# A change to a kernel

A Trainium2 kernel in raw Bass. Each change is traced through the code before it is run; then its result is given, and at the end why.

## The inputs

From the reference program:

~~~python
kernel_name = 'mk_conv_seq_d2_conv_nchw256_r2_6fe9de'
~~~

The reference program's inputs, by name, type and shape:

~~~text
x: float32 [8, 128, 32, 32]
L0_conv_norm_w: float32 [128]
L0_conv_norm_b: float32 [128]
L0_conv_wq: float32 [128, 128]
L0_conv_bq: float32 [128]
L0_conv_wk: float32 [128, 128]
L0_conv_bk: float32 [128]
L0_conv_wv: float32 [128, 128]
L0_conv_bv: float32 [128]
L0_conv_wp: float32 [128, 128]
L0_conv_bp: float32 [128]
L1_conv_w1: float32 [49, 32]
L1_conv_b1: float32 [32]
L1_conv_w2: float32 [32, 3]
L1_conv_b2: float32 [3]
L1_conv_wr: float32 [128, 128]
~~~

## The kernel

This version passes the check below. Parts that the changes do not touch are left out, as marked.

~~~python
from contextlib import ExitStack
import numpy as np
import concourse.bass as bass
from concourse import mybir
F32 = mybir.dt.float32
F32R = mybir.dt.float32r
ALU = mybir.AluOpType
ACT = mybir.ActivationFunctionType
AX = mybir.AxisListType
B, C, SIDE = 8, 128, 32
N = SIDE * SIDE
P = 128
HALF = 512
TILES = N // P
GROUPS = 16
GN_EPS = 1e-6
SCALE = float(C) ** -0.5
# ... lines 18 to 41 left out
T_END = T_COS + N
# ... lines 43 to 64 left out
def shape_tables():
# ... lines 66 to 74 left out
    for a in range(-r, r + 1):
# ... lines 76 to 79 left out
        o.append(z.T @ (dft.conj().T @ wrapped @ dft) @ z)
# ... lines 81 to 102 left out
    for c in range(2):
        for hl in range(16):
            for a in range(NZ):
                for q in range(NZ):
                    v = z[16 * c + hl, a]
                    syn[hl * NZ + q, T_PR + c * P + a * NZ + q] = v
                    for half in (0, LO):
                        syn[half + a * NZ + q, T_EX + c * CH + hl * NZ + q] = -v
    for third in (0, K_MID, K_LO):
        syn[third:third + NF, T_COS:T_COS + N] = \
# ... lines 113 to 126 left out
    for i, (a, b) in enumerate(taps):
# ... lines 128 to 137 left out
def attention_filter_kernel(nc, x, norm_w, norm_b, wq, bq, wk, bk, wv, bv, wp, bp, w1, b1, w2, b2,
                            wr, xt, ana, syn, gam, misc, out):
    x_v = x.rearrange("b c h w -> b c (h w)")
    out_v = out.rearrange("b c h w -> c b (h w)")
    with ExitStack() as ctx:
        def sb(name, shape, dt=F32):
            return ctx.enter_context(nc.sbuf_tensor(name, shape, dt))
        def sem(name):
            return ctx.enter_context(nc.semaphore(name))
        X = sb("X", [P, B * N])
        T = sb("T", [P, N])
        XTF = sb("XTF", [P, N])
        HNH, HNL = sb("HNH", [P, N], F32R), sb("HNL", [P, N], F32R)
        QH, QL = sb("QH", [P, N], F32R), sb("QL", [P, N], F32R)
        KH, KL = sb("KH", [P, N], F32R), sb("KL", [P, N], F32R)
        VH, VL = sb("VH", [P, TILES, P], F32R), sb("VL", [P, TILES, P], F32R)
        E = sb("E", [P, 4 * N])
        ETH = sb("ETH", [P, 2 * TILES * HALF], F32R)
        ETL = sb("ETL", [P, 2 * TILES * HALF], F32R)
        XTH, XTL = sb("XTH", [P, TILES, P], F32R), sb("XTL", [P, TILES, P], F32R)
        R = sb("R", [P, B * UR])
        ANH, ANL = sb("ANH", [P, UW], F32R), sb("ANL", [P, UW], F32R)
        MISC = sb("MISC", [P, M_END])
        WRAW = E[:, 0:5 * P].rearrange("p (i c) -> p i c", i=5)
        WT = E[:, 5 * P:9 * P].rearrange("p (i c) -> p i c", i=4)
        WPT = E[:, 9 * P:10 * P]
        WH, WL = sb("WH", [P, 4, P], F32R), sb("WL", [P, 4, P], F32R)
        VEC = sb("VEC", [P, 6])
# ... lines 166 to 171 stand in the diff
        GA, GB = sb("GA", [P, 1]), sb("GB", [P, 1])
        GAO = sb("GAO", [P, 1])
        MINUS_HALF, ONE = sb("MINUS_HALF", [P, 1]), sb("ONE", [P, 1])
        UNUSED = sb("UNUSED", [P, 1])
        NMX, RS, RI = sb("NMX", [P, 2]), sb("RS", [P, 4]), sb("RI", [P, 4])
        W1, B1, W2 = sb("W1", [NK, HID]), sb("B1", [HID, 1]), sb("W2", [HID, 3])
        B2 = sb("B2", [NK, 3])
        C25, W1S, HIDV = sb("C25", [NF, B]), sb("W1S", [NF, HID]), sb("HIDV", [HID, B])
        ML = sb("ML", [NK, ML_END, B])
        FR = R[:, :].rearrange("p (b u) -> p b u", b=B)[:, :, UO + 2 * CH:UO + UA]
        K = sb("K", [NK, B])
        K3 = sb("K3", [K_ROWS, 2 * B], F32R)
        PS = ctx.enter_context(nc.psum_tensor("PS", [P, 8 * HALF], F32))
        eye = MISC[:, M_EYE:M_EYE + P]
        avg = MISC[:, M_AVG:M_AVG + P]
        QI, KI, VI, RI_ = 0, 1, 2, 3
        def s_bank(t):
            return PS[:, (t % 2) * N:(t % 2 + 1) * N]
        def bank(i, n=HALF, parts=P):
            return PS[0:parts, i * HALF:i * HALF + n]
# ... lines 192 to 197 stand in the diff
        def carve(n):
            a = at[0]
            at[0] += n
            return ETH[:, a:a + n], ETL[:, a:a + n]
        SYH, SYL = carve(T_END)
# ... lines 203 to 205 left out
        VTH, VTL = carve(4 * P)
        GH, GL = carve(4 * CH)
        ZH, ZL = carve(N)
        KB = carve(P)[0]
# ... lines 210 to 215 stand in the diff
        G3S = T[0:NK, 7 * P:8 * P]
        GC = T[0:CH, 5 * P:5 * P + B * 4 * NZ]
# ... lines 218 to 224 stand in the diff
            p_s v_mx a_exp v_ri g_scl p_tr a_hi v_lo
            p_pv v_x1 g_x1 p_xt a_xh v_xl p_u a_ur
            v_m2 a_mag p_c25 v_c25 p_hid v_hid p_par v_ml v_n2 a_nr a_lam v_ex a_ex p_sum v_k
            p_k3 a_k3 v_k3 g_g3z a_gam g_gam p_g v_g a_sh v_syl
# ... lines 229 to 232 left out
        def passes(hi1, lo1, hi2, lo2):
            return ((hi1, hi2), (hi1, lo2), (lo1, hi2))
# ... lines 235 to 249 left out
        def is_later(n):
            return not isinstance(n, int) or n > 0
        @block.sync
        def _(sp):
# ... lines 254 to 256 left out
            sp.wait_ge(s["d_vec"], 16 * 6)
# ... lines 258 to 264 left out
            for b in range(1, B):
                sp.dma_start(X[:, b * N:(b + 1) * N], x_v[b]).then_inc(s["d_xs"], 16)
# ... lines 267 to 277 left out
            with sp.Fori(0, B - 1) as b:
                sp.wait_ge(s["v_o"], 2 * b + 2)
                sp.dma_start(out_v[:, bass.ds(b, 1), :], X[:, bass.ds(b * N, N)])\
                    .then_inc(s["d_out"], 16)
            for h in range(2):
                half = slice(h * HALF, (h + 1) * HALF)
                sp.wait_ge(s["v_o"], 2 * (B - 1) + h + 1)
                sp.dma_start(out_v[:, B - 1, half], X[:, (B - 1) * N + h * HALF:][:, 0:HALF])\
# ... lines 286 to 288 left out
        def _(pe):
            def mm(o, a, b_, start, stop):
                return pe.matmul(o, a, b_, start=start, stop=stop)
            pe.wait_ge(s["d_misc"], 16)
            def group_norm_mean(n, bk_):
                pe.wait_ge(s["v_st"], 3 * n + 3)
                mm(bank(bk_)[:, GN1_AT:GN1_AT + 1], avg, MV[:, 0:1], True, True)\
                    .then_inc(s["p_gn1"], 1)
            def group_norm_variance(n, bk_):
                pe.wait_ge(s["v_gn"], 6 * n + 2)
                mm(bank(bk_)[:, GN2_AT:GN2_AT + 1], avg, GD[:], True, True).then_inc(s["p_gn2"], 1)
            group_norm_mean(0, PV_BANK)
            pe.wait_ge(s["d_w"], 16 * 3)
            pe.wait_ge(s["d_w2"], 16 * 2)
            for slot, i in enumerate((0, 1, 3, 4)):
                ins = pe.transpose(bank(MISC_BANK)[:, slot * P:(slot + 1) * P], WRAW[:, i, :], eye)
            ins.then_inc(s["p_wt"], 1)
            group_norm_variance(0, PV_BANK)
            pe.wait_ge(s["v_wpt"], 1)
            pe.wait_ge(s["v_gn"], 3)
            pe.wait_ge(s["d_vec"], 16 * 6)
            mm(bank(PV_BANK)[:, 0:P], WRAW[:, 2, :], WPT, True, True)
# ... lines 311 to 323 stand in the diff
                                                      HNH[:, h * HALF:(h + 1) * HALF],
# ... lines 325 to 337 stand in the diff
                                 r[:, h * HALF:(h + 1) * HALF], n == 0, n == 2)
                ins.then_inc(s["p_s"], 1)
            def transposes(b, t):
                pe.wait_ge(s["g_scl"], TILES * b + t + 1)
                for k in range(2):
                    if is_later(b) or t > 0:
                        pe.wait_ge(s["v_lo"], 2 * (TILES * b + t) + k - 1)
                    for j in range(4):
                        c0 = (t % 4) * N + (4 * k + j) * P
                        ins = pe.transpose(bank(ET_BANK + k)[:, j * P:(j + 1) * P],
                                           E[:, c0:c0 + P], eye)
                    ins.then_inc(s["p_tr"], 1)
            def values(b, h, c, pv=PV_BANK):
                if c == 0:
                    pe.wait_ge(s["v_lo"], 16 * b + 8 * h + 8)
                    if pv == PV_BANK and (is_later(b) or h > 0):
# ... lines 354 to 358 left out
                for j in (2 * c, 2 * c + 1):
                    e0 = (h * TILES + j) * HALF
                    for n, (a, r) in enumerate(passes(VH[:, j, :], VL[:, j, :],
                                                      ETH[:, e0:e0 + HALF], ETL[:, e0:e0 + HALF])):
                        ins = mm(bank(pv), a, r, j == 0 and n == 0, j == TILES - 1 and n == 2)
# ... lines 364 to 367 left out
            def out_project(p, h, nxt):
                pe.wait_ge(s["v_ol"], 2 * p + h + 1)
                if h == 0:
                    if is_later(p):
                        pe.wait_ge(s["a_ur"], p + 1)
                else:
                    pe.wait_ge(s["v_xl"], 2 * p + 1)
                    if nxt:
                        pe.wait_ge(s["v_gn"], 6 * p + 15)
                d_ = slice(h * HALF, (h + 1) * HALF)
                for n, (a, r) in enumerate(passes(WH[:, VI, :], WL[:, VI, :],
                                                  HNH[:, d_], HNL[:, d_])):
                    ins = mm(bank(MISC_BANK), a, r, n == 0, n == 2)
                ins.then_inc(s["p_op"], 1)
            def x1_transposes(p, h):
                pe.wait_ge(s["v_x1"], 2 * p + h + 1)
                for j in range(4):
                    c0 = h * HALF + j * P
                    ins = pe.transpose(bank(MISC_BANK)[:, j * P:(j + 1) * P], T[:, c0:c0 + P], eye)
                ins.then_inc(s["p_xt"], 1)
            def features(t, o):
                start, width, at = ana_cols(t)
                cols = slice(start, start + width)
                for n, (a, r) in enumerate(passes(XTH[:, t, :], XTL[:, t, :],
# ... lines 392 to 395 left out
            def analysis(p):
                pe.wait_ge(s["v_xl"], 2 * p + 2)
                pe.wait_ge(s["g_al"], 1)
# ... lines 399 to 401 left out
            def rt(n):
                pe.wait_ge(s["g_rst"], 2 * n + 2)
                if is_later(n):
# ... lines 405 to 407 left out
                for i, c in enumerate((1, 2, 3, 0)):
# ... lines 409 to 411 left out
            def r3(n, after_mix=True):
# ... lines 413 to 417 left out
                for c in range(2):
                    w = slice(T_PR + c * P, T_PR + (c + 1) * P)
                    d_ = slice((2 + c) * P, (3 + c) * P)
                    for a, r in passes(SYH[0:CH, w], SYL[0:CH, w], RTH[0:CH, d_], RTL[0:CH, d_]):
                        ins = mm(bank(5)[:, 0:P], a, r, m == 0, m == 5)
                        m += 1
                ins.then_inc(s["p_r3"], 1)
            def v3(n):
                pe.wait_ge(s["a_r3"], n + 1)
                pe.wait_ge(s["v_g3s"], n + 1)
                mm(bank(5)[:, P:2 * P], G3S, R3S, True, True).then_inc(s["p_v3"], 1)
            def vt(n):
                pe.wait_ge(s["v_gl"], n + 1)
                for i in range(4):
                    d_ = slice(i * P, (i + 1) * P)
                    g = slice(i * CH, (i + 1) * CH)
                    jobs = list(passes(GH[0:CH, g], GL[0:CH, g], RTH[0:CH, d_], RTL[0:CH, d_]))
                    if i >= 2:
                        if i == 2:
                            pe.wait_ge(s["v_v3l"], n + 1)
                        w = slice(T_EX + (i - 2) * CH, T_EX + (i - 1) * CH)
                        jobs += [(SYH[:, w], V3), (SYL[0:NK, w], V3[0:NK, :])]
                    for m, (a, r) in enumerate(jobs):
                        ins = mm(bank(6)[0:CH, d_], a, r, m == 0, m == len(jobs) - 1)
                ins.then_inc(s["p_vt"], 1)
            def khat(n, h):
# ... lines 444 to 446 left out
                if is_later(n):
                    pe.wait_ge(s["a_kh2"], 2 * n + h - 1)
                w = slice(T_COS + h * HALF, T_COS + (h + 1) * HALF)
                mm(bank(2 + h), KB[0:K_ROWS, :], SYH[0:K_ROWS, w], True, True)\
                    .then_inc(s["p_kh"], 1)
            def z(b, h):
                pe.wait_ge(s["v_vtl"], b + 1)
                jobs = []
                d_ = slice((2 + h) * P, (3 + h) * P)
                for a, r in passes(VTH[0:CH, d_], VTL[0:CH, d_], SYH[0:CH, T_U2:T_U2 + HALF],
                                   SYL[0:CH, T_U2:T_U2 + HALF]):
                    jobs.append((bank(h), a, r))
                w = slice(T_U1 + h * 256, T_U1 + (h + 1) * 256)
                grid = bank(h).rearrange("c (h w) -> c h w", w=SIDE)
                for i in range(2):
                    d_ = slice(i * P, (i + 1) * P)
                    for a, r in passes(VTH[0:CH, d_], VTL[0:CH, d_], SYH[0:CH, w], SYL[0:CH, w]):
                        jobs.append((grid[:, :, 16 * i:16 * (i + 1)], a,
                                     r.rearrange("c (h w) -> c h w", w=16)))
                for m, (o, a, r) in enumerate(jobs):
                    ins = mm(o, a, r, m == 0, m == len(jobs) - 1)
                ins.then_inc(s["p_z"], 1)
            def mix(b, h, last=False):
# ... lines 470 to 473 left out
                if is_later(b):
                    pe.wait_ge(s["v_o"], 2 * b + h - 1)
                d_ = slice(h * HALF, (h + 1) * HALF)
                for m, (a, r) in enumerate(passes(WH[:, RI_, :], WL[:, RI_, :],
                                                  ZH[:, d_], ZL[:, d_])):
                    ins = mm(bank(MIX_BANK[h]), a, r, m == 0, m == 2)
                ins.then_inc(s["p_o"], 1)
# ... lines 481 to 489 stand in the diff
                        values(p, 0, 2)
                    if cur:
                        if t >= 2:
                            pe.wait_ge(s["a_exp"], TILES * b + t - 1)
# ... lines 494 to 504 left out
                            values(p, 1, 1, pv=pv)
                            x1_transposes(p, 0)
                        if t == 4:
                            values(p, 1, 2, pv=pv)
# ... lines 509 to 514 stand in the diff
                    if t == 4:
                        if prev:
                            pe.wait_ge(s["v_xl"], 2 * p + 1)
                        if cur:
                            group_norm_bias(b)
# ... lines 520 to 527 left out
                    if t == 6:
                        if prev:
                            out_project(p, 1, nxt)
                        if cur:
                            if not prev:
                                pe.wait_ge(s["v_w1s"], 1)
# ... lines 534 to 538 left out
                                features(k, o)
                        if prev:
                            x1_transposes(p, 1)
                        if cur:
                            values(b, 0, 1)
# ... lines 544 to 549 stand in the diff
                        project(b + 1, KI, "p_k", N)
                    if prev:
                        analysis(p)
                else:
                    pe.wait_ge(s["v_xl"], 2 * p + 2)
# ... lines 555 to 561 left out
            for b in range(B):
                ins = mm(A[0:NF, b:b + 1], R[:, b * UR + UO + 2 * CH + NF:b * UR + UO + UA],
# ... lines 564 to 566 left out
            mm(D[0:HID, 0:B], W1S[:], C25[:], True, True).then_inc(s["p_hid"], 1)
            pe.wait_ge(s["v_hid"], 1)
            for j in range(3):
                ins = mm(A[0:NK, 32 + j * B:32 + (j + 1) * B],
                         W2[:, j:j + 1].broadcast_to([HID, NK]), HIDV[:], True, True)
            ins.then_inc(s["p_par"], 1)
            def kernel_and_borders():
                pe.wait_ge(s["a_ex"], 1)
                mm(A[0:NK, 64:64 + B], MISC[0:NK, M_ONES:M_ONES + NK], ML[:, ML_K, :], True, True)\
                    .then_inc(s["p_sum"], 1)
                pe.wait_ge(s["v_k"], 1)
                for g, w in enumerate((M_SEL, M_SELT)):
                    ins = mm(A[0:K_ROWS, K3_AT + g * B:K3_AT + (g + 1) * B],
# ... lines 580 to 584 left out
                for i in range(2 * NZ):
                    ins = mm(bank(5)[0:CH, i * 2 * B:(i + 1) * 2 * B],
# ... lines 587 to 589 left out
                for i in range(NK):
                    ins = mm(bank(4)[0:NK, i * B:(i + 1) * B], GAM3R[:, i * NK:(i + 1) * NK],
# ... lines 592 to 601 left out
            def step(i, more):
                z(i, 0)
                if more:
                    r3(i + 1, after_mix=is_later(i))
# ... lines 606 to 610 left out
                    vt(i + 1)
                mix(i, 0, last=more == 0)
                if more > 1:
                    rt(i + 2)
                mix(i, 1, last=more == 0)
# ... lines 616 to 622 stand in the diff
                act.dma_start(VEC[:, i:i + 1], v.rearrange("(c a) -> c a", a=1))\
                    .then_inc(s["d_vec"], 16)
# ... lines 625 to 634 stand in the diff
            def value_hi(b, k, prev):
                act.wait_ge(s["d_xt"], 16 * b + 16)
                if prev and k == 0:
                    act.wait_ge(s["p_vf"], b)
                if prev and k == 1:
                    act.wait_ge(s["p_pv"], 2 * b)
                act.activation(VH[:, 4 * k:4 * k + 4, :], xt_half(k), ACT.Copy)\
                    .then_inc(s["a_vh"], 1)
            def out_hi(p, h, pv=PV_BANK):
                act.wait_ge(s["p_pv"], 2 * p + h + 1)
# ... lines 645 to 653 stand in the diff
            def project_hi(dst, base, bias, done, out_sem, b):
                for h in range(2):
                    act.wait_ge(s[done], 2 * b + h + 1)
# ... lines 657 to 662 stand in the diff
                               bias=NMX[:, t % 2:t % 2 + 1],
                               accum_out=RS[:, t % 4:t % 4 + 1]).then_inc(s["a_exp"], 1)
            def et_hi(b, t):
                h, i = t // 4, t % 4
                et = ETH[:, :].rearrange("p (h j n) -> p h j n", h=2, j=TILES)
                for k in range(2):
                    act.wait_ge(s["p_tr"], 2 * (TILES * b + t) + k + 1)
                    act.activation(et[:, h, 4 * k:4 * k + 4, i * P:(i + 1) * P],
                                   bank(ET_BANK + k).rearrange("p (j n) -> p j n", j=4),
                                   ACT.Copy).then_inc(s["a_hi"], 1)
            def misc_hi(dst, done, n, out_sem):
                act.wait_ge(s[done], n)
                act.activation(dst, bank(MISC_BANK).rearrange("p (j n) -> p j n", j=4), ACT.Copy)\
                    .then_inc(s[out_sem], 1)
            def k_hi(n):
                if is_later(n):
# ... lines 679 to 681 left out
                act.activation(KB[0:K_ROWS, :], K3[:, bass.ds(n, 1)].bitcast(F32)
                               .broadcast_to([K_ROWS, P]), ACT.Copy).then_inc(s["a_kbh"], 1)
            def g_hi(n):
                act.wait_ge(s["v_gf"], n + 1)
                if is_later(n):
                    act.wait_ge(s["p_vt"], n)
                act.activation(GH[0:CH, :], GF[0:CH, :], ACT.Copy).then_inc(s["a_gh"], 1)
            def khat_copy(n, h):
                act.wait_ge(s["p_kh"], 2 * n + h + 1)
                if is_later(n):
                    act.wait_ge(s["g_kx"], 2 * n + h - 1)
                act.activation(KHAT[:, h * HALF:(h + 1) * HALF], bank(2 + h), ACT.Copy)\
                    .then_inc(s["a_kh2"], 1)
            def copy(dst, src, done, n, out_sem):
                act.wait_ge(s[done], n)
                act.activation(dst, src, ACT.Copy).then_inc(s[out_sem], 1)
            def z_hi(b, h):
                d_ = slice(h * HALF, (h + 1) * HALF)
                copy(ZH[:, d_], ZF[:, d_], "v_z", 2 * b + h + 1, "a_zh")
# ... lines 701 to 707 left out
                copy(VTH[0:CH, :], bank(6, HALF, CH), "p_vt", n + 1, "a_vth")
            def image(b, cur, prev, nxt):
                p = b - 1
                if not cur:
# ... lines 712 to 720 stand in the diff
                        misc_hi(XTH[:, 0:4, :], "p_xt", 2 * p + 1, "a_xh")
                    if cur and t >= 2:
                        et_hi(b, t - 2)
                    if prev and t == 1:
# ... lines 725 to 728 left out
                    if t == 2 and not cur:
                        act.wait_ge(s["d_syn"], 32)
                        act.wait_ge(s["p_pv"], 2 * p + 1)
                        act.activation(SYH[:, 0:T_COS], SYF, ACT.Copy).then_inc(s["a_sh"], 1)
                        act.activation(SYH[:, T_COS:T_END], COSF[:], ACT.Copy)\
# ... lines 734 to 748 left out
                if nxt:
                    project_hi(QH, 0, BQS[:, 0:1], "p_q", "a_qh", b + 1)
                    project_hi(KH, N, VEC[:, 3:4], "p_k", "a_kh", b + 1)
                if prev:
                    act.wait_ge(s["p_u"], p + 1)
                    act.activation(R[:, bass.ds(p * UR, UR)],
                                   bank(MISC_BANK if cur else LAST_U_BANK, UR), ACT.Copy)\
# ... lines 756 to 764 left out
            act.activation(GAMR, GAMS, ACT.Copy).then_inc(s["a_gam"], 1)
            def roots():
# ... lines 767 to 769 left out
                act.activation(GAM3R, GAM3S, ACT.Copy).then_inc(s["a_gam"], 1)
            def first():
                roots()
                act.wait_ge(s["v_ex"], 1)
                act.activation(ML[:, ML_K, :], ML[:, ML_E, :], ACT.Exp, scale=-1.0)\
                    .then_inc(s["a_ex"], 1)
                act.wait_ge(s["p_k3"], 1)
                act.activation(K3[:], bank(6)[0:K_ROWS, K3_AT:K3_AT + 2 * B], ACT.Copy)\
# ... lines 778 to 805 left out
        def _(dve):
            TT, TS, STT = dve.tensor_tensor, dve.tensor_scalar, dve.scalar_tensor_tensor
            def stats(n):
                for h in range(2):
                    dve.bn_stats(STAT[:, 6 * h:6 * h + 6], X[:, bass.ds(n * N + h * HALF, HALF)])\
                        .then_inc(s["v_st"], 1)
                dve.wait_ge(s["v_st"], 3 * n + 2)
            def stats_end():
                dve.bn_aggr(MV[:], STAT[:]).then_inc(s["v_st"], 1)
            def group_norm_a(n, bk_):
                dve.wait_ge(s["p_gn1"], n + 1)
                TT(GM[:], bank(bk_)[:, GN1_AT:GN1_AT + 1], MV[:, 0:1], ALU.subtract)\
                    .then_inc(s["v_gn"], 1)
                dve.wait_ge(s["v_gn"], 6 * n + 1)
                TS(GD[:], GM[:], GM[:, 0:1], MV[:, 1:2], ALU.mult, ALU.add)\
                    .then_inc(s["v_gn"], 1)
            def group_norm_b(n, bk_):
                dve.wait_ge(s["p_gn2"], n + 1)
                TS(GS[:], bank(bk_)[:, GN2_AT:GN2_AT + 1], GN_EPS, None, ALU.add)\
                    .then_inc(s["v_gn"], 1)
            def group_norm_c(n):
                if is_later(n):
                    dve.wait_ge(s["v_gao"], n)
                    dve.wait_ge(s["p_bv"], n)
                dve.wait_ge(s["g_gn"], n + 1)
                TS(GA[:], GD[:], VEC[:, 0:1], None, ALU.mult).then_inc(s["v_gn"], 1)
                dve.wait_ge(s["v_gn"], 6 * n + 4)
                TS(GS[:], GM[:], MV[:, 0:1], GA[:, 0:1], ALU.add, ALU.mult)\
                    .then_inc(s["v_gn"], 1)
                dve.wait_ge(s["v_gn"], 6 * n + 5)
                TS(GB[:], GS[:], -1.0, VEC[:, 1:2], ALU.mult, ALU.add).then_inc(s["v_gn"], 1)
                dve.wait_ge(s["v_gn"], 6 * n + 6)
            def bias_of(n):
# ... lines 839 to 877 stand in the diff
                    dve.wait_ge(s[done], 2 * b + h + 1)
# ... lines 879 to 884 stand in the diff
                    .then_inc(s["v_mx"], 1)
            def row_sum(b, t):
                dve.wait_ge(s["a_exp"], TILES * b + t + 1)
                dve.reciprocal(RI[:, t % 4:t % 4 + 1], RS[:, t % 4:t % 4 + 1])\
                    .then_inc(s["v_ri"], 1)
            def et_lo(b, t):
                h, i = t // 4, t % 4
                etl, eth = (e[:, :].rearrange("p (h j n) -> p h j n", h=2, j=TILES)
                            for e in (ETL, ETH))
                for k in range(2):
                    dve.wait_ge(s["a_hi"], 2 * (TILES * b + t) + k + 1)
                    part = (slice(None), h, slice(4 * k, 4 * k + 4), slice(i * P, (i + 1) * P))
                    TT(etl[part], bank(ET_BANK + k).rearrange("p (j n) -> p j n", j=4),
                       eth[part].bitcast(F32), ALU.subtract).then_inc(s["v_lo"], 1)
            def misc_lo(lo, hi, done, n, out_sem):
                dve.wait_ge(s[done], n)
                TT(lo, bank(MISC_BANK).rearrange("p (j n) -> p j n", j=4), hi.bitcast(F32),
                   ALU.subtract).then_inc(s[out_sem], 1)
            def out_lo(p, h, pv=PV_BANK):
                d_ = slice(h * HALF, (h + 1) * HALF)
                dve.wait_ge(s["a_oh"], 2 * p + h + 1)
                STT(out=HNL[:, d_], in0=bank(pv), scalar=GAO[:, 0:1],
                    in1=HNH[:, d_].bitcast(F32), op0=ALU.mult, op1=ALU.subtract)\
                    .then_inc(s["v_ol"], 1)
            def residual(p, h):
# ... lines 910 to 912 left out
                STT(out=T[:, h * HALF:(h + 1) * HALF], in0=bank(MISC_BANK),
                    scalar=BV[:, bass.ds(p, 1)], in1=X[:, bass.ds(p * N + h * HALF, HALF)],
                    op0=ALU.add, op1=ALU.add).then_inc(s["v_x1"], 1)
            def lo(dst, full, hi, done, n, out_sem):
                dve.wait_ge(s[done], n)
                TT(dst, full, hi.bitcast(F32), ALU.subtract).then_inc(s[out_sem], 1)
            def g_full(n):
                if is_later(n):
                    dve.wait_ge(s["v_gl"], n)
                gc = GC[:, bass.ds(n * 4 * NZ, 4 * NZ)]
                TT(GF[0:CH, :].rearrange("p (c w q) -> p c w q", c=4, w=16),
                   gc.rearrange("p (c a q) -> p c a q", c=4, a=1).broadcast_to([CH, 4, 16, NZ]),
                   MISC[0:CH, M_MASK:M_MASK + 16].rearrange("p (c w q) -> p c w q", c=1, q=1)
                   .broadcast_to([CH, 4, 16, NZ]), ALU.mult).then_inc(s["v_gf"], 1)
            def g3_copy(n):
                if is_later(n):
# ... lines 929 to 941 left out
            def z_sum(b, h):
                d_ = slice(h * HALF, (h + 1) * HALF)
                dve.wait_ge(s["p_z"], 2 * b + h + 1)
                dve.wait_ge(s["g_kx"], 2 * b + h + 1)
                if is_later(b):
                    dve.wait_ge(s["g_zl"], 2 * b + h - 1)
                TT(ZF[:, d_], bank(h), KX[:, d_], ALU.add).then_inc(s["v_z"], 1)
            def z_lo_last(h):
                d_ = slice(h * HALF, (h + 1) * HALF)
                lo(ZL[:, d_], ZF[:, d_], ZH[:, d_], "a_zh", 2 * (B - 1) + h + 1, "v_zl")
            def result(b, h):
                dve.wait_ge(s["p_o"], 2 * b + h + 1)
                xs = X[:, bass.ds(b * N + h * HALF, HALF)]
                TT(xs, bank(MIX_BANK[h]), xs, ALU.add).then_inc(s["v_o"], 1)
# ... lines 956 to 963 stand in the diff
                        residual(p, 0)
                    if prev and t == 4:
                        misc_lo(XTL[:, 0:4, :], XTH[:, 0:4, :], "a_xh", 2 * p + 1, "v_xl")
                    if cur and t == 6:
                        if prev:
                            dve.wait_ge(s["v_ol"], 2 * b)
                        dve.tensor_copy(GAO[:], GA[:]).then_inc(s["v_gao"], 1)
                    if cur:
                        row_max(b, t)
                    if nxt and t == 6:
                        group_norm_c(b + 1)
# ... lines 975 to 978 left out
                    if nxt and t == 2:
                        dve.wait_ge(s["d_xs"], 16 * (B - 1))
                        stats(b + 1)
                    if nxt and t == 5:
                        group_norm_b(b + 1, MISC_BANK)
# ... lines 984 to 1003 left out
                    if not prev and t == 3:
                        dve.wait_ge(s["p_w1s"], 1)
                        dve.tensor_copy(W1S[:], bank(PV_BANK)[0:NF, W1S_AT:W1S_AT + HID])\
                            .then_inc(s["v_w1s"], 1)
                    if t == 2 and not cur:
                        dve.wait_ge(s["a_sh"], 2)
                        TT(SYL[:, 0:T_COS], SYF, SYH[:, 0:T_COS].bitcast(F32), ALU.subtract)\
                            .then_inc(s["v_syl"], 1)
                        mid = SYH[K_MID:K_LO, T_COS:T_END]
                        TT(mid, COSF[K_MID:K_LO, :], mid.bitcast(F32),
                           ALU.subtract).then_inc(s["v_syl"], 1)
# ... lines 1015 to 1018 left out
                if nxt:
                    project_lo(QL, QH, 0, BQS[:, 0:1], "a_qh", "v_ql", b + 1)
                    project_lo(KL, KH, N, VEC[:, 3:4], "a_kh", "v_kl", b + 1)
# ... lines 1022 to 1024 left out
            TT(FR, FR, FR, ALU.mult).then_inc(s["v_m2"], 1)
            dve.wait_ge(s["v_m2"], 1)
            TT(FR[:, :, 0:NF], FR[:, :, 0:NF], FR[:, :, NF:2 * NF], ALU.add)\
# ... lines 1028 to 1031 left out
            TS(HIDV[:], D[0:HID, 0:B], B1[:, 0:1], 0.0, ALU.add, ALU.max).then_inc(s["v_hid"], 1)
# ... lines 1033 to 1042 left out
            def params():
                dve.wait_ge(s["p_par"], 1)
                for j, row in enumerate((ML_P, ML_P + 1, ML_P2)):
                    small(TS(ML[:, row, :], A[0:NK, 32 + j * B:32 + (j + 1) * B], B2[:, j:j + 1],
                             None, ALU.add))
                settle()
            def mlp_kernel():
                small(STT(out=m(ML_ABS, 2), in0=m(ML_P, 2), scalar=-1.0, in1=m(ML_P, 2),
                          op0=ALU.mult, op1=ALU.max))
# ... lines 1052 to 1054 left out
                small(TS(m(ML_TINY), m(ML_BIG), 1e-36, None, ALU.is_lt))
                small(TS(m(ML_RB), m(ML_BIG), 1e-36, None, ALU.max))
# ... lines 1057 to 1059 left out
                small(TT(m(ML_S, 4), m(ML_P, 4), wide(ML_RB, 4), ALU.mult))
                settle()
                p1 = ML[:, ML_S + 1:ML_S + 4:2, :]
                small(TT(p1, p1, wide(ML_TINY, 2), ALU.add))
                settle()
                small(TT(m(ML_SQ, 2), m(ML_S, 2), m(ML_S, 2), ALU.mult))
                settle()
                TT(m(ML_N2), m(ML_SQ), m(ML_SQ + 1), ALU.add).then_inc(s["v_n2"], 1)
                small(TS(m(ML_GE), m(ML_S + 1), 0.0, None, ALU.is_lt))
                small(TS(m(ML_GE + 1), m(ML_S + 1), 0.0, None, ALU.is_ge))
                small(TS(m(ML_SGN), m(ML_S), 0.0, None, ALU.is_ge))
                settle()
                small(TS(m(ML_SGN), m(ML_SGN), 2.0, -1.0, ALU.mult, ALU.add))
                dve.wait_ge(s["a_nr"], 1)
                small(TT(m(ML_M), m(ML_A + 1), m(ML_NR), ALU.add))
                settle()
                small(TT(m(ML_D), m(ML_M), m(ML_A), ALU.subtract))
                small(TT(m(ML_NN), m(ML_M), m(ML_M), ALU.mult))
                settle()
                small(TT(m(ML_SC, 2), m(ML_GE, 2), wide(ML_D, 2), ALU.mult))
                small(TT(m(ML_NN), m(ML_NN), m(ML_SQ), ALU.add))
                settle()
                small(TT(m(ML_SC, 2), m(ML_SC, 2), wide(ML_A, 2), ALU.add))
                small(dve.reciprocal(m(ML_RN), m(ML_NN)))
                settle()
                small(TT(m(ML_SC), m(ML_SC), m(ML_SGN), ALU.mult))
                settle()
                x_, y_ = MISC[0:NK, M_XY:M_XY + 1], MISC[0:NK, M_XY + 1:M_XY + 2]
                small(TS(m(ML_UV, 2), m(ML_SC, 2), x_, None, ALU.mult))
                dve.wait_ge(s["a_lam"], 1)
                small(TS(m(ML_L2), m(ML_LAM), KEPS, None, ALU.add))
                settle()
                small(STT(out=m(ML_UV), in0=m(ML_SC + 1), scalar=y_, in1=m(ML_UV), op0=ALU.mult,
                          op1=ALU.subtract))
                small(STT(out=m(ML_UV + 1), in0=m(ML_SC), scalar=y_, in1=m(ML_UV + 1),
                          op0=ALU.mult, op1=ALU.add))
                small(dve.reciprocal(m(ML_L2), m(ML_L2)))
                settle()
                small(STT(out=m(ML_LAM, 2), in0=m(ML_LAM, 2), scalar=2.0, in1=m(ML_LAM, 2),
                          op0=ALU.mult, op1=ALU.mult))
                small(TT(m(ML_UV, 2), m(ML_UV, 2), m(ML_UV, 2), ALU.mult))
                settle()
                small(dve.reciprocal(m(ML_LAM, 2), m(ML_LAM, 2)))
                small(TT(m(ML_UV, 2), m(ML_UV, 2), wide(ML_RN, 2), ALU.mult))
                settle()
                small(TT(m(ML_UV, 2), m(ML_UV, 2), m(ML_LAM, 2), ALU.mult))
                settle()
                TT(m(ML_E), m(ML_UV), m(ML_UV + 1), ALU.add).then_inc(s["v_ex"], 1)
                dve.wait_ge(s["p_sum"], 1)
                small(TS(ML[:, ML_RS, :], A[0:NK, 64:64 + B], KEPS, None, ALU.add))
# ... lines 1110 to 1112 left out
                TT(K[:], ML[:, ML_K, :], ML[:, ML_RS, :], ALU.mult).then_inc(s["v_k"], 1)
# ... lines 1114 to 1166 left out
        def _(pool):
            TT = pool.tensor_tensor
            pool.memset(MINUS_HALF[:], -0.5).then_inc(s["g_one"], 1)
            pool.memset(ONE[:], 1.0).then_inc(s["g_one"], 1)
            pool.memset(UNUSED[:], 0.0).then_inc(s["g_zero"], 1)
            pool.memset(GAO[:], 1.0).then_inc(s["g_x1"], 1)
            pool.wait_ge(s["g_one"], 1)
            def rstd(n):
                pool.wait_ge(s["v_gn"], 6 * n + 3)
                TT(GD[:], GS[:], MINUS_HALF[:], ALU.pow).then_inc(s["g_gn"], 1)
            def hn_lo(b):
                pool.wait_ge(s["a_hh"], b + 2)
                for h in range(2):
                    d_ = slice(h * HALF, (h + 1) * HALF)
                    TT(HNL[:, d_], XTF[:, d_], HNH[:, d_].bitcast(F32), ALU.subtract)\
                        .then_inc(s["g_hl"], 1)
            def value_lo(b, k):
# ... lines 1184 to 1190 stand in the diff
                pool.wait_ge(s["v_ri"], TILES * b + t + 1)
                e = E[:, (t % 4) * N:(t % 4 + 1) * N]
                TT(e, e, RI[:, t % 4:t % 4 + 1].broadcast_to([P, N]), ALU.mult)\
                    .then_inc(s["g_scl"], 1)
            def keep_x1(p, h):
                pool.wait_ge(s["v_x1"], 2 * p + h + 1)
                pool.tensor_copy(X[:, bass.ds(p * N + h * HALF, HALF)],
                                 T[:, h * HALF:(h + 1) * HALF]).then_inc(s["g_x1"], 1)
            def rst(n):
                if is_later(n):
# ... lines 1201 to 1208 left out
            def k_x1(n, h):
                d_ = slice(h * HALF, (h + 1) * HALF)
                pool.wait_ge(s["a_kh2"], 2 * n + h + 1)
                if is_later(n):
                    pool.wait_ge(s["v_z"], 2 * n + h - 1)
                TT(KX[:, d_], KHAT[:, d_], X[:, bass.ds(n * N + h * HALF, HALF)], ALU.mult)\
                    .then_inc(s["g_kx"], 1)
            def z_lo(b, h):
                d_ = slice(h * HALF, (h + 1) * HALF)
                pool.wait_ge(s["a_zh"], 2 * b + h + 1)
                TT(ZL[:, d_], ZF[:, d_], ZH[:, d_].bitcast(F32), ALU.subtract)\
                    .then_inc(s["g_zl"], 1)
            def image(b, cur, prev, nxt):
                p = b - 1
                for t in range(TILES):
# ... lines 1224 to 1231 left out
                    if nxt and t == 5:
                        rstd(b + 1)
                    if cur:
                        scale(b, t)
# ... lines 1236 to 1243 left out
            for n, (full, part) in enumerate(((GAMS, GAMR), (GAM3S, GAM3R))):
# ... lines 1245 to 1250 left out
                TT(mid, full[K_MID:K_LO, :], mid.bitcast(F32), ALU.subtract)\
# ... lines 1252 to 1270 left out
def kernel(**inputs):
# ... lines 1272 to 1277 left out
    named = [(n, np.ascontiguousarray(inputs[n])) for n in _ORDER] \
        + [("xt", np.ascontiguousarray(tokens.reshape(B, P, N)))] + list(tables.items())
# ... lines 1280 to 1287 left out
~~~

## The check

Each version is built for the chip and then run in the instruction-level simulator with its race detector on. The run must end, and the outputs must be finite and agree with the reference within bounds. A version can fail by a data race, a semaphore race, a deadlock, NaN or inf, wrong values, a read of memory that it has not written, or a refusal by the build. The simulator fills memory that was never written with NaN and refuses most reads of bytes that still belong to an earlier tile.

## Change 1, to the kernel above

~~~diff
--- before.py
+++ after.py
@@ -166,6 +166,7 @@
         WVF = sb("WVF", [P, P])
         BQS, BVP = sb("BQS", [P, 1]), sb("BVP", [P, 1])
         BV = sb("BV", [P, B])
+        BQK0 = sb("BQK0", [P, 2])
         STAT = sb("STAT", [P, 12])
         MV = sb("MV", [P, 2])
         GM, GD, GS = sb("GM", [P, 1]), sb("GD", [P, 1]), sb("GS", [P, 1])
@@ -192,6 +193,7 @@
         ET_BANK, PV_BANK, MISC_BANK = 4, 6, 7
         K3_AT = 96
         GN1_AT, GN2_AT, GN3_AT, W1S_AT = 256, 288, 304, 320
+        BQK_AT = 384
         LAST_PV_BANK, LAST_U_BANK = 0, 1
         MIX_BANK = (5, 7)
         at = [0]
@@ -210,6 +212,7 @@
         GAM3R, GAMR = carve(NK * NK)
         GAM3R, GAMR = GAM3R[0:K_ROWS, :], GAMR[0:K_ROWS, 0:GAM]
         GAMS, GAM3S = E[0:K_ROWS, 0:GAM], E[0:K_ROWS, GAM:GAM + NK * NK]
+        W0H, W0L = (e[:, 0:2 * P].rearrange("p (i c) -> p i c", i=2) for e in (ETH, ETL))
         KHAT, KX, ZF, GF = E[:, 0:N], E[:, N:2 * N], E[:, 2 * N:3 * N], E[:, 3 * N:3 * N + 4 * CH]
         RST = T[:, 0:4 * P]
         R3S = T[0:NK, 4 * P:5 * P]
@@ -218,7 +221,7 @@
         G3C = E[0:NK, 3 * N + 4 * CH:3 * N + 4 * CH + B * NK]
         names = """
             d_x0 d_xs d_xt d_w d_w2 d_vec d_misc d_ana d_syn d_mlp d_gam d_out
-            g_one g_zero p_wt v_wpt v_wt p_bvp v_bvp v_bqs a_wh v_wl a_ah g_al p_w1s v_w1s a_root
+            d_x0b g_x0l v_wvf p_gb v_bq0 v_wl0 a_wh0 g_one g_zero p_wt v_wpt v_wt p_bvp v_bvp v_bqs a_wh v_wl a_ah g_al p_w1s v_w1s a_root
             v_st p_gn1 p_gn2 v_gn g_gn v_t a_hh v_hl g_hl
             p_q a_qh v_ql p_k a_kh v_kl p_vf a_vh g_vl
             a_oh v_ol p_op p_bv v_bv v_gao
@@ -311,13 +314,13 @@
             mm(bank(PV_BANK)[:, P:P + 1], WPT, VEC[:, 4:5], True, True).then_inc(s["p_bvp"], 1)
             def group_norm_bias(n):
                 pe.wait_ge(s["v_gn"], 6 * n + 6)
+                if not is_later(n):
+                    pe.wait_ge(s["v_wvf"], 1)
                 mm(bank(MISC_BANK)[:, GN3_AT:GN3_AT + 1], WVF[:], GB[:], True, True)\
                     .then_inc(s["p_bv"], 1)
             def project(of, w, done, base):
                 for h in range(2):
-                    if base == 0 and not is_later(of):
-                        pe.wait_ge(s["v_hl"], h + 1)
-                    elif base == 0:
+                    if base == 0:
                         pe.wait_ge(s["g_hl"], 2 * of + h - 1)
                     o = PS[:, base + h * HALF:base + (h + 1) * HALF]
                     for n, (a, r) in enumerate(passes(WH[:, w, :], WL[:, w, :],
@@ -325,13 +328,36 @@
                                                       HNL[:, h * HALF:(h + 1) * HALF])):
                         ins = mm(o, a, r, n == 0, n == 2)
                     ins.then_inc(s[done], 1)
+            def project_first(w, done, base, h):
+                bk_ = base + h * HALF
+                d_ = slice(h * HALF, (h + 1) * HALF)
+                pe.wait_ge(s["a_wh0"], 1)
+                pe.wait_ge(s["a_hh"], h + 1)
+                for n, (a, r) in enumerate(passes(W0H[:, w, :], W0L[:, w, :],
+                                                  HNH[:, d_], HNL[:, d_])):
+                    if n == 1:
+                        pe.wait_ge(s["g_x0l"], h + 1)
+                    if n == 2:
+                        pe.wait_ge(s["v_wl0"], w + 1)
+                    ins = mm(PS[:, bk_:bk_ + HALF], a, r, n == 0, n == 2)
+                ins.then_inc(s[done], 1)
+            def bias_first():
+                pe.wait_ge(s["v_gn"], 6)
+                for w in (QI, KI):
+                    ins = mm(bank(ET_BANK + 1)[:, BQK_AT + w:BQK_AT + w + 1], WT[:, w, :], GB[:],
+                             True, True)
+                ins.then_inc(s["p_gb"], 1)
             def scores(b, t):
                 q0 = slice(t * P, (t + 1) * P)
                 for n, (a, r) in enumerate(passes(QH[:, q0], QL[:, q0], KH, KL)):
-                    if t == 0 and n == 0:
+                    if t == 0 and n == 0 and not is_later(b):
+                        pe.wait_ge(s["v_kl"], 2)
+                    elif t == 0 and n == 0:
                         pe.wait_ge(s["v_ql"], 2 * b + 2)
                         pe.wait_ge(s["a_kh"], 2 * b + 2)
-                    if t == 0 and n == 1:
+                    if t == 1 and n == 0 and not is_later(b):
+                        pe.wait_ge(s["v_ql"], 2)
+                    if t == 0 and n == 1 and is_later(b):
                         pe.wait_ge(s["v_kl"], 2 * b + 2)
                     for h in range(2):
                         ins = mm(s_bank(t)[:, h * HALF:(h + 1) * HALF], a,
@@ -481,9 +507,11 @@
             def image(b, cur, prev, nxt):
                 p = b - 1
                 if not prev:
-                    pe.wait_ge(s["v_wl"], 1)
-                    project(0, QI, "p_q", 0)
-                    project(0, KI, "p_k", N)
+                    project_first(QI, "p_q", N, 0)
+                    bias_first()
+                    project_first(KI, "p_k", 0, 0)
+                    project_first(KI, "p_k", 0, 1)
+                    project_first(QI, "p_q", N, 1)
                 pv = PV_BANK if cur else LAST_PV_BANK
                 for t in range(TILES):
                     if prev and t == 0:
@@ -509,6 +537,7 @@
                     else:
                         if t == 3:
                             pe.wait_ge(s["d_mlp"], 16 * 4)
+                            pe.wait_ge(s["v_bvp"], 1)
                             mm(bank(PV_BANK)[0:NF, W1S_AT:W1S_AT + HID],
                                MISC[0:NK, M_SEL:M_SEL + NF], W1[:], True, True)\
                                 .then_inc(s["p_w1s"], 1)
@@ -544,6 +573,8 @@
                 if cur:
                     transposes(b, 6)
                     if nxt:
+                        if not prev:
+                            pe.wait_ge(s["v_wl"], 1)
                         pe.wait_ge(s["a_exp"], TILES * b + TILES - 1)
                         project(b + 1, QI, "p_q", 0)
                         pe.wait_ge(s["a_exp"], TILES * b + TILES)
@@ -616,7 +647,8 @@
             synthesis(first, step, pe)
         @block.scalar
         def _(act):
-            act.dma_start(X[:, 0:N], x_v[0]).then_inc(s["d_x0"], 16)
+            for done, half in (("d_x0", slice(0, HALF)), ("d_x0b", slice(HALF, N))):
+                act.dma_start(X[:, half], x_v[0][:, half]).then_inc(s[done], 16)
             for i, w in ((3, wp), (2, wv)):
                 act.dma_start(WRAW[:, i, :], w).then_inc(s["d_w2"], 16)
             for i, v in enumerate((norm_w, norm_b, bq, bk, bv, bp)):
@@ -625,10 +657,8 @@
             act.wait_ge(s["g_one"], 2)
             act.wait_ge(s["g_zero"], 1)
             act.activation(UNUSED[:], ONE[:], ACT.Exp).then_inc(s["a_root"], 1)
-            act.wait_ge(s["v_wt"], 4)
-            act.activation(WH[:], WT, ACT.Copy).then_inc(s["a_wh"], 1)
             def hn_hi(b, prev):
-                act.wait_ge(s["v_t"], b + 2)
+                act.wait_ge(s["v_t"], b)
                 if prev:
                     act.wait_ge(s["p_op"], 2 * b - 2)
                 act.activation(HNH[:], XTF[:], ACT.Copy).then_inc(s["a_hh"], 1)
@@ -645,9 +675,15 @@
                 act.activation(HNH[:, h * HALF:(h + 1) * HALF], bank(pv), ACT.Identity,
                                scale=GAO[:, 0:1]).then_inc(s["a_oh"], 1)
             for h in range(2):
-                act.wait_ge(s["v_t"], h + 1)
-                act.activation(HNH[:, h * HALF:(h + 1) * HALF], T[:, h * HALF:(h + 1) * HALF],
+                act.wait_ge(s["d_x0b" if h else "d_x0"], 16)
+                act.activation(HNH[:, h * HALF:(h + 1) * HALF], X[:, h * HALF:(h + 1) * HALF],
                                ACT.Copy).then_inc(s["a_hh"], 1)
+            act.wait_ge(s["v_wt"], 2)
+            act.wait_ge(s["v_gn"], 4)
+            act.activation(W0H, WT[:, 0:2, :], ACT.Identity, scale=GA[:, 0:1])\
+                .then_inc(s["a_wh0"], 1)
+            act.wait_ge(s["v_wt"], 4)
+            act.activation(WH[:], WT, ACT.Copy).then_inc(s["a_wh"], 1)
             act.wait_ge(s["d_ana"], 16)
             act.activation(ANH[:, 0:UA], R[:, 0:UA], ACT.Copy).then_inc(s["a_ur"], 1)
             act.activation(ANH[:, UA:UW], R[:, UA:UW], ACT.Copy).then_inc(s["a_ah"], 1)
@@ -657,6 +693,11 @@
                     act.activation(dst[:, h * HALF:(h + 1) * HALF],
                                    PS[:, base + h * HALF:base + (h + 1) * HALF], ACT.Identity,
                                    bias=bias).then_inc(s[out_sem], 1)
+            def project_hi_first(dst, base, i, done, out_sem, h):
+                act.wait_ge(s[done], h + 1)
+                act.activation(dst[:, h * HALF:(h + 1) * HALF],
+                               PS[:, base + h * HALF:base + (h + 1) * HALF], ACT.Identity,
+                               bias=BQK0[:, i:i + 1]).then_inc(s[out_sem], 1)
             def exp(b, t):
                 act.wait_ge(s["v_mx"], TILES * b + t + 1)
                 act.activation(E[:, (t % 4) * N:(t % 4 + 1) * N], s_bank(t), ACT.Exp,
@@ -712,9 +753,11 @@
                     act.wait_ge(s["a_root"], 1)
                     act.activation(UNUSED[:], ONE[:], ACT.Sqrt).then_inc(s["a_root"], 1)
                 if not prev:
-                    act.wait_ge(s["v_bqs"], 1)
-                    project_hi(QH, 0, BQS[:, 0:1], "p_q", "a_qh", b)
-                    project_hi(KH, N, VEC[:, 3:4], "p_k", "a_kh", b)
+                    act.wait_ge(s["v_bq0"], 2)
+                    project_hi_first(QH, N, 0, "p_q", "a_qh", 0)
+                    project_hi_first(KH, 0, 1, "p_k", "a_kh", 0)
+                    project_hi_first(KH, 0, 1, "p_k", "a_kh", 1)
+                    project_hi_first(QH, N, 0, "p_q", "a_qh", 1)
                 pv = PV_BANK if cur else LAST_PV_BANK
                 for t in range(TILES):
                     if prev and t == 4:
@@ -839,39 +882,45 @@
                 dve.wait_ge(s["p_bv"], n + 1)
                 TT(BV[:, n:n + 1] if isinstance(n, int) else BV[:, bass.ds(n, 1)],
                    bank(MISC_BANK)[:, GN3_AT:GN3_AT + 1], BVP[:], ALU.add).then_inc(s["v_bv"], 1)
-            dve.wait_ge(s["d_x0"], 16)
-            stats(0)
+            for h in range(2):
+                dve.wait_ge(s["d_x0b" if h else "d_x0"], 16)
+                dve.bn_stats(STAT[:, 6 * h:6 * h + 6], X[:, h * HALF:(h + 1) * HALF])\
+                    .then_inc(s["v_st"], 1)
+            dve.wait_ge(s["v_st"], 2)
             stats_end()
             group_norm_a(0, PV_BANK)
             dve.wait_ge(s["p_wt"], 1)
             mb = bank(MISC_BANK)
             dve.tensor_copy(WPT, mb[:, 2 * P:3 * P]).then_inc(s["v_wpt"], 1)
+            group_norm_b(0, PV_BANK)
             TS(WT[:, QI, :], mb[:, 0:P], SCALE, None, ALU.mult).then_inc(s["v_wt"], 1)
             dve.tensor_copy(WT[:, KI, :], mb[:, P:2 * P]).then_inc(s["v_wt"], 1)
+            dve.wait_ge(s["d_vec"], 16 * 6)
+            group_norm_c(0)
+            dve.wait_ge(s["a_wh0"], 1)
+            for i in range(2):
+                STT(out=W0L[:, i, :], in0=WT[:, i, :], scalar=GA[:, 0:1],
+                    in1=W0H[:, i, :].bitcast(F32), op0=ALU.mult, op1=ALU.subtract)\
+                    .then_inc(s["v_wl0"], 1)
             dve.tensor_copy(WT[:, RI_, :], mb[:, 3 * P:4 * P]).then_inc(s["v_wt"], 1)
-            group_norm_b(0, PV_BANK)
             dve.wait_ge(s["p_bvp"], 1)
             dve.tensor_copy(WT[:, VI, :], bank(PV_BANK)[:, 0:P]).then_inc(s["v_wt"], 1)
-            dve.tensor_copy(WVF[:], bank(PV_BANK)[:, 0:P])
-            dve.wait_ge(s["d_vec"], 16 * 6)
+            TS(BQS[:], VEC[:, 2:3], SCALE, None, ALU.mult).then_inc(s["v_bqs"], 1)
+            dve.wait_ge(s["v_bqs"], 1)
+            dve.wait_ge(s["p_gb"], 1)
+            for i, b_ in enumerate((BQS[:], VEC[:, 3:4])):
+                TT(BQK0[:, i:i + 1], bank(ET_BANK + 1)[:, BQK_AT + i:BQK_AT + i + 1], b_, ALU.add)\
+                    .then_inc(s["v_bq0"], 1)
+            dve.tensor_copy(WVF[:], bank(PV_BANK)[:, 0:P]).then_inc(s["v_wvf"], 1)
             TT(BVP[:], bank(PV_BANK)[:, P:P + 1], VEC[:, 5:6], ALU.add).then_inc(s["v_bvp"], 1)
-            TS(BQS[:], VEC[:, 2:3], SCALE, None, ALU.mult).then_inc(s["v_bqs"], 1)
-            group_norm_c(0)
+            def weights_lo():
+                dve.wait_ge(s["a_wh"], 1)
+                TT(WL[:], WT, WH[:].bitcast(F32), ALU.subtract).then_inc(s["v_wl"], 1)
+                dve.wait_ge(s["v_bvp"], 1)
             def hn(b):
                 dve.wait_ge(s["g_vl"], 2 * b)
                 TS(XTF[:], X[:, bass.ds(b * N, N)], GA[:], GB[:],
                    ALU.mult, ALU.add).then_inc(s["v_t"], 1)
-            for h in range(2):
-                d_ = slice(h * HALF, (h + 1) * HALF)
-                TS(T[:, d_], X[:, d_], GA[:], GB[:], ALU.mult, ALU.add).then_inc(s["v_t"], 1)
-            dve.wait_ge(s["a_wh"], 1)
-            TT(WL[:], WT, WH[:].bitcast(F32), ALU.subtract).then_inc(s["v_wl"], 1)
-            for h in range(2):
-                d_ = slice(h * HALF, (h + 1) * HALF)
-                dve.wait_ge(s["a_hh"], h + 1)
-                TT(HNL[:, d_], T[:, d_], HNH[:, d_].bitcast(F32), ALU.subtract)\
-                    .then_inc(s["v_hl"], 1)
-            dve.wait_ge(s["v_bvp"], 1)
             def project_lo(dst, hi, base, bias, done, out_sem, b):
                 for h in range(2):
                     d_ = slice(h * HALF, (h + 1) * HALF)
@@ -879,6 +928,12 @@
                     STT(out=dst[:, d_], in0=PS[:, base + h * HALF:base + (h + 1) * HALF],
                         scalar=bias, in1=hi[:, d_].bitcast(F32), op0=ALU.add, op1=ALU.subtract)\
                         .then_inc(s[out_sem], 1)
+            def project_lo_first(dst, hi, base, i, done, out_sem, h):
+                d_ = slice(h * HALF, (h + 1) * HALF)
+                dve.wait_ge(s[done], h + 1)
+                STT(out=dst[:, d_], in0=PS[:, base + h * HALF:base + (h + 1) * HALF],
+                    scalar=BQK0[:, i:i + 1], in1=hi[:, d_].bitcast(F32), op0=ALU.add,
+                    op1=ALU.subtract).then_inc(s[out_sem], 1)
             def row_max(b, t):
                 dve.wait_ge(s["p_s"], TILES * b + t + 1)
                 dve.tensor_reduce(NMX[:, t % 2:t % 2 + 1], s_bank(t), AX.X, ALU.max, negate=True)\
@@ -956,8 +1011,12 @@
             def image(b, cur, prev, nxt):
                 p = b - 1
                 if not prev:
-                    project_lo(QL, QH, 0, BQS[:, 0:1], "a_qh", "v_ql", b)
-                    project_lo(KL, KH, N, VEC[:, 3:4], "a_kh", "v_kl", b)
+                    dve.wait_ge(s["v_bq0"], 2)
+                    project_lo_first(QL, QH, N, 0, "a_qh", "v_ql", 0)
+                    project_lo_first(KL, KH, 0, 1, "a_kh", "v_kl", 0)
+                    project_lo_first(KL, KH, 0, 1, "a_kh", "v_kl", 1)
+                    project_lo_first(QL, QH, N, 0, "a_qh", "v_ql", 1)
+                    weights_lo()
                 pv = PV_BANK if cur else LAST_PV_BANK
                 for t in range(TILES):
                     if prev and t == 3:
@@ -1184,7 +1243,13 @@
                 pool.wait_ge(s["a_vh"], 2 * b + k + 1)
                 TT(VL[:, 4 * k:4 * k + 4, :], xt_half(k),
                    VH[:, 4 * k:4 * k + 4, :].bitcast(F32), ALU.subtract).then_inc(s["g_vl"], 1)
-            rstd(0)
+            for h in range(2):
+                d_ = slice(h * HALF, (h + 1) * HALF)
+                pool.wait_ge(s["a_hh"], h + 1)
+                TT(HNL[:, d_], X[:, d_], HNH[:, d_].bitcast(F32), ALU.subtract)\
+                    .then_inc(s["g_x0l"], 1)
+                if h == 0:
+                    rstd(0)
             pool.wait_ge(s["a_ah"], 1)
             TT(ANL[:], R[:, 0:UW], ANH[:].bitcast(F32), ALU.subtract).then_inc(s["g_al"], 1)
             def scale(b, t):
~~~

### Trace

1. The diff in order.
   - New SBUF tensor `BQK0` [P, 2], column `BQK_AT` = 384, views `W0H`/`W0L` on `ETH`/`ETL` columns 0:256, and seven semaphores.
   - PE: `group_norm_bias` waits `v_wvf`. `project` loses its `v_hl` branch. `project_first`, `bias_first` and changed waits in `scores` are added. Image 0 projects Q to base N and K to base 0. `v_bvp` is waited at t == 3, and `v_wl` before `project(1)`.
   - ACT: the X load is split. `HNH` comes from X, `W0H` is added, `WH` moves, `hn_hi` waits `v_t` b, and `project_hi_first` is added.
   - DVE: per-half stats, reordered setup, `W0L`, `BQK0`, `weights_lo`, `project_lo_first`. The `T` writes and DVE `HNL` writes are gone.
   - Pool: writes `HNL` for image 0 around `rstd(0)`.

2. Does the algebra hold? The old input was GA*x+GB per input channel, which is the partition. `W0H` is `WT` with `scale=GA[:, 0:1]`, and `W0L` is `WT*GA - W0H`. `bias_first` forms WT.T @ GB, and `BQK0` adds `BQS` or `VEC[:, 3:4]`. `WT[:, QI, :]` and `BQS` both carry SCALE. W'.T x + W.T GB + b equals the old value, apart from rounding.

3. Is X whole before its readers? Each half has its own semaphore, `d_x0` and `d_x0b`, each waited at 16. DVE and ACT wait per half. Pool waits `a_hh` h+1, which follows ACT's wait for the same half. `v_st` still goes 1, 2, then 3 on `bn_aggr`; PE waits 3. This closes.

4. Setup cycle? DVE: `group_norm_a` gives `v_gn` 2, `p_wt` leads to `v_wpt` 1, and `group_norm_b` waits `p_gn2`. PE issues the transposes, then the variance on `v_gn` 2, and only then waits `v_wpt` and `v_gn` 3. Pool does `HNL` half 0 (needs `a_hh` 1), then `rstd(0)` on `v_gn` 3, giving `g_gn` 1. `group_norm_c(0)` raises `v_gn` to 4, 5, 6. ACT needs `v_wt` 2 and `v_gn` 4 for `W0H`; both `v_wt` increments precede `group_norm_c`. DVE then waits `a_wh0` 1, which is reachable. `p_bvp` needs only `v_wpt`, `v_gn` 3 and DMAs. `p_gb` needs the first Q projection, whose waits are `a_wh0` 1, `a_hh` 1, `g_x0l` 1 and `v_wl0` 1, all issued before DVE's `p_gb` wait. No cycle.

5. Operands of `project_first`. Passes are (W0H,HNH), (W0H,HNL), (W0L,HNH). Pass 0 waits `a_wh0` and `a_hh` h+1, pass 1 waits `g_x0l` h+1, and pass 2 waits `v_wl0` w+1, with QI=0 and KI=1. Each operand has its producer awaited. `bias_first` reads `WT` slots 0 and 1, ordered by `v_wt` 2 through `a_wh0`, and `GB` by `v_gn` 6.

6. Banks in image 0. Q half 0 goes to bank 2, bias to bank 5, K halves to banks 0 and 1, Q half 1 to bank 3. ACT reads bank 2 after `p_q` 1, 0 after `p_k` 1, 1 after `p_k` 2, 3 after `p_q` 2; the PE issue order gives exactly those counts. DVE reads each bank after `a_qh`/`a_kh`. The order Q0, K0, K1, Q1 is the same on PE, ACT and DVE, so there is no wrong count.

7. Can `scores(0, 0)` overwrite a bank still being read, or read Q too early? It writes banks 0 and 1 and waits `v_kl` 2. On DVE, QL half 0 precedes both KL halves, and DVE is strict FIFO per the Trainium skill's PSUM page. So `v_kl` 2 covers both K banks and Q columns 0:128. t = 1 writes banks 2 and 3 and waits `v_ql` 2, which covers bank 3 and QH half 1. A middle t (5) uses only completed Q and K, with the `a_exp` wait for t >= 2. For b ≥ 1 the old waits remain: image 1 waits `v_ql` 4 and `v_kl` 4.

8. Two `start=True` matmuls, columns 384 and 385 of bank 5: does the second spoil the first? The Trainium skill's PSUM page states that `first_mm` clears bits, not data, and neither column accumulates. DVE reads both after `p_gb` 1. PE next writes bank 5 in `transposes(0, 0)` after `g_scl` 1, which follows `v_ri`, later on DVE. Closed.

9. Lifetime of `W0H`/`W0L` in `ETH`/`ETL`. The first overwrite is `et_hi(0, 0)`, after `p_tr` 1. TensorE matmuls complete in program order, so all `project_first` reads are over; DVE's own read of `W0H` precedes `v_wl0` 2, which PE awaited. `et_lo` waits `a_hi`. Closed.

10. Lifetime of `WT`, E columns 640:1152. `exp(0, 0)` writes E 0:1024. Is the delayed `WL` subtraction done? `weights_lo()` precedes `row_max(0, 0)` on DVE, and ACT awaits `v_mx` 1. ACT's `WH` read is covered by DVE's wait on `a_wh` 1 in `weights_lo()`, ahead of `v_mx` 1, and PE's `WT` and `WPT` reads precede `p_s` 1. The delay does not reach the overwrite.

11. `WL` first use: PE `project(1, QI)` has the new `v_wl` 1 wait, and `v_wl` follows `a_wh`. `project(1, ..)` with h=0 waits `g_hl` 1, unaffected because the image-0 `HNL` uses `g_x0l`.

12. Changed counters. `v_t` lost two increments: `hn(1)` gives 1, and `hn_hi(1)` now waits 1; `hn_hi(7)` waits 7. `a_hh` keeps its two, so `hn_lo(1)` waiting 3 is right. Hidden waits on `v_t` or `v_hl` cannot be checked. `HNH` is overwritten by `hn_hi(1)` after ACT has passed `p_q` 2 and `p_k` 2, so PE and Pool reads are over.

13. PV_BANK. DVE now reads columns 0:129 into `WVF` and `BVP` late. PE's W1S write at t == 3 has the new `v_bvp` 1 wait. `WVF` is guarded by `v_wvf` in `group_norm_bias(0)`, and `BVP` by DVE's `v_bvp` wait inside `weights_lo`. In MISC_BANK, DVE's late slot-3 copy precedes every `v_st` 6 or `v_wvf` that PE awaits.

14. `BQK0` and `BQS`: DVE waits `v_bqs` 1, then both engines wait `v_bq0` 2. The removed ACT wait on `v_bqs` is implied by it, also for image 1. `VEC` is covered by `d_vec` 96 on DVE.

15. Legality. Pool's new subtraction has SBUF operands only. `BQK0` takes one PSUM input. Both stationary and moving operands of the hi/lo matmuls are F32R. `W0H` and its source are [P, 2, 128]. Growth is 8 data bytes per partition; the total cannot be formed since UR, UW and M_END are left out.

16. Weighing: every printed new read has a producer awaited, and no cycle appears. The riskiest access is `scores(0, 0)` on banks 0 and 1 with QL half 0, closed by `pe.wait_ge(s["v_kl"], 2)` and the DVE order. What remains is hidden waits on `v_t`/`v_hl`. The forecast is a pass.

Verdict before the run: it passes the check (chance of passing: 87 in 100).

### Result

The version passed the check. It also gave the right result on a Trainium2 chip.

## Why change 1 passed

A near version deadlocked:

~~~text
DeadlockException: Deadlock detected!
simulate(): machine quiescent with 44 timeline(s) still parked — deadlock:
  core 0 I-1607: parked on SemWait { wait: SyncWait { sync_type: semaphore, id: 139, ant_name: Some("v_t"), wait_mode: sem_ge_imm, wait_value: Some(2), wait_reg: None }, receive_overhead_ns: 8 }
  core 0 I-2183: parked on SemWait { wait: SyncWait { sync_type: semaphore, id: 164, ant_name: Some("a_hi"), wait_mode: sem_ge_imm, wait_value: Some(11), wait_reg: None }, receive_overhead_ns: 7 }
[cut]
~~~

From that version to this one:

~~~diff
--- before.py
+++ after.py
@@ -659,5 +659,5 @@
             act.activation(UNUSED[:], ONE[:], ACT.Exp).then_inc(s["a_root"], 1)
             def hn_hi(b, prev):
-                act.wait_ge(s["v_t"], b + 1)
+                act.wait_ge(s["v_t"], b)
                 if prev:
                     act.wait_ge(s["p_op"], 2 * b - 2)
~~~

The easiest place to break is the renumbering of `v_t`. The old setup wrote `T` in two halves, each with `.then_inc(s["v_t"], 1)`, so `hn(1)` brought the count to 3 and `hn_hi` waited for `b + 2`. The change removes both increments: image 0 now takes `HNH` straight from X, after `d_x0` and `d_x0b`. Only `hn(b)` still raises `v_t` in the printed code, so `hn(1)` gives 1, and `act.wait_ge(s["v_t"], b)` asks for 1 in image 1.

The near version asked for `b + 1`. Its message shows I-1607 parked on `v_t` with value 2, which fits `hn_hi(1)`: one increment exists, and a second could come only from a later image. ACT's queue is in order, so its later work stops as well. The second timeline, parked on `a_hi` 11, fits `et_lo(0, 5)` with k = 0, since 2*5 + 0 + 1 = 11. It is likely DVE waiting for a copy that ACT never reached; the call sites are left out.

The rule comes from the code and the message: an absolute semaphore threshold must not exceed the increments that its producer can make while the waiter is parked, and it should count the increment whose work the waiter needs. `a_hh` needed no shift, because ACT still makes its two setup increments and `hn_lo` still waits for `b + 2`.

The trace in hindsight. Step 12 decided it: it recounted `v_t` as 1 after `hn(1)` and matched it to the new wait, exactly where the near version deadlocked. Steps 7, 9 and 10 recount correctly for the score banks, the `ETH`/`ETL` views and the late `WL` subtraction. Step 12 left hidden waits on `v_t` or `v_hl` open; the pass settles that none blocks the run. Step 15 could not form the space total, and the successful build settles that. The chip result is a separate correct run.

To carry over. When a change removes setup increments of a semaphore that later per-image waits count absolutely, recount the first image after setup and shift every threshold by the exact number removed, leaving alone counters whose increments only moved.
